# A change to a kernel

A Trainium2 kernel in raw Bass. Each change is traced through the code before it is run; then its result is given, and at the end why.

## The inputs

The reference program's inputs, by name, type and shape:

~~~text
x: float32 [4, 256, 256]
itok_BxS_13_99985: int32 [4, 256]
ctx_2048: float32 [4, 256, 256]
L0_ffn_gate_cp: float32 [2033]
L0_ffn_up_cp: float32 [2033]
L0_ffn_down_cp: float32 [2033]
L1_xattn_Wq: float32 [256, 256]
L1_xattn_bq: float32 [256]
L1_xattn_Wkv: float32 [256, 512]
L1_xattn_bkv: float32 [512]
L1_xattn_Wp: float32 [256, 256]
L1_xattn_bp: float32 [256]
L1_ffn_sw1: float32 [128, 256]
L1_ffn_swg: float32 [128, 256]
L1_ffn_sw2: float32 [256, 128]
L1_ffn_rw1: float32 [16, 128, 64]
L1_ffn_rwg: float32 [16, 128, 64]
L1_ffn_rw2: float32 [16, 64, 128]
L1_ffn_Wg: float32 [16, 256]
L1_ffn_Wdown: float32 [64, 256]
L1_ffn_Wup: float32 [256, 64]
L1_ffn_biases: float32 [16]
~~~

## The kernel

This version passes the check below. Parts that the changes do not touch are left out, as marked.

~~~python
import math
from contextlib import ExitStack
import numpy as np
import concourse.bass as bass
from concourse import mybir
FP32, FP32R, BF16 = mybir.dt.float32, mybir.dt.float32r, mybir.dt.bfloat16
I32, U16, U8 = mybir.dt.int32, mybir.dt.uint16, mybir.dt.uint8
ACT, ALU, AX = mybir.ActivationFunctionType, mybir.AluOpType, mybir.AxisListType
P = 128
T, D = 1024, 256
NT, NK = T // P, D // P
HALF = 512
NE0 = 4
VOCAB = 12500
INTER = 1024
NC = INTER // P
NCP = int(INTER * D / 128.9)
# ... lines 18 to 22 left out
RING = 4
def spline_tables():
    n = T * D
    t = np.linspace(0.0, NCP - 1.0, n, dtype=np.float64)
    seg = np.clip(np.floor(t).astype(np.int64), 0, NCP - 2).reshape(INTER, 2, P)
    step = (NCP - 1.0) / (n - 1)
    i = np.arange(INTER)
    first = 127 * (i // 64) + 2 * (i % 64)
    cr = 0.5 * np.array([[0, -1, 2, -1], [2, 0, -5, 3], [0, 1, 4, -3], [0, 0, -1, 1]], np.float64)
    a = np.zeros((4, 4, 2, 2, INTER))
    for c in range(2):
        middle = (256.0 * i + 128.0 * c + 63.5) * step
        for side in range(2):
            g = middle - (first - 1 + c + side)
            for q in range(4):
# ... lines 38 to 52 stand in the diff
    return b.astype(np.uint32).view(np.float32)
class Chain:
    def __init__(self, eng, sem):
        self.eng, self.sem, self.n, self.loop = eng, sem, 0, 0
# ... lines 57 to 66 left out
def schedule():
    order = [("norm", 0, n) for n in range(4)]
    order += [("z", j) for j in range(3)] + [("spline", 0)]
    for j in range(16):
# ... lines 71 to 73 left out
        if 1 + j < 12:
            order.append(("spline", 1 + j))
# ... lines 76 to 88 left out
BANKS = {"spline": 2, "gu": 2, "y": 0}
ORDER = schedule()
FIRST, _n = {}, 0
for _entry in ORDER:
    FIRST[_entry] = _n
# ... lines 94 to 96 left out
KV = range(FIRST[("key", 0)], FIRST[("key", 0)] + 8)
ATTENTION = ORDER.index(("query", 3)) + 1
def drained(n):
    return n + 1 if n < KV[0] else n + 1 - len(KV)
def build(nc, x, ident, ctx_t, tok, cpw, table, stacked, upper, wq, bq, wkv, bkv, bv_t, wp, bp,
# ... lines 102 to 104 left out
    wrow = nc.dram_tensor("router_rows", (NE, T), FP32, kind="Internal").ap()
    es = ExitStack()
    with es:
        limit = nc.sbuf_usable_end
        at = {"": (nc.sbuf_base + 63) // 64 * 64}
        def place(region, name, shape, dt):
            size = int(np.prod(shape[1:])) * {FP32: 4, FP32R: 4, I32: 4, BF16: 2, U16: 2, U8: 1}[dt]
            offset = at[region]
            at[region] = offset + (size + 63) // 64 * 64
            assert at[region] <= limit, (name, at[region], limit)
            return nc.alloc_sbuf_tensor_at(name, shape, dt, offset=offset)
# ... lines 116 to 119 left out
        hh = place("", "hh", [P, NK, T], FP32R)
        hl = place("", "hl", [P, NK, T], FP32R)
        idf = place("", "idf", [P, P], FP32)
        idb = place("", "idb", [P, P], BF16)
        NH = 3
        gate_s = [place("", f"gate_s{n}", [P, HALF], FP32) for n in range(NH)]
        prod = [place("", f"prod{n}", [P, HALF], FP32) for n in range(NH)]
        ph = [place("", f"ph{n}", [P, HALF], FP32R) for n in range(NH)]
        pl = [place("", f"pl{n}", [P, HALF], FP32R) for n in range(NH)]
# ... lines 129 to 139 left out
        base = at[""]
        at["A"] = base
        ch = place("A", "ch", [P, NK, T], FP32R)
        cl = place("A", "cl", [P, NK, T], FP32R)
        wkvh = place("A", "wkvh", [P, NK, 2 * D], FP32R)
        wkvl = place("A", "wkvl", [P, NK, 2 * D], FP32R)
        w3h = [place("A", f"w3h{m}", [P, NK, T], FP32R) for m in range(2)]
        w3l = [place("A", f"w3l{m}", [P, NK, T], FP32R) for m in range(2)]
        at["S"] = at["A"]
        dnh = place("A", "dnh", [P, NC, D], FP32R)
        dnl = place("A", "dnl", [P, NC, D], FP32R)
# ... lines 151 to 166 stand in the diff
        ks = place("K", "ks", [P, NT * HEADS], FP32)
        krs = place("K", "krs", [P, NT * HEADS], FP32)
        vround = place("K", "vround", [P, NK, T], BF16)
        at["B"] = base
# ... lines 171 to 178 left out
        qT = [place("B", f"qT{n}", [P, T], BF16) for n in range(2)]
        kT = [place("B", f"kT{n}", [P, T], BF16) for n in range(2)]
        pu = [place("B", f"pu{n}", [P, T], U16) for n in range(4)]
        pT = [place("B", f"pT{n}", [P, T], BF16) for n in range(4)]
# ... lines 183 to 188 left out
        at["C"] = at["B"]
# ... lines 190 to 219 left out
        at["D"] = base
        xlh = place("D", "xlh", [P, T], FP32R)
        xll = place("D", "xll", [P, T], FP32R)
# ... lines 223 to 227 left out
        wT = place("D", "wT", [NE, T], FP32)
        wb = [place("D", f"wb{n}", [P, T], FP32) for n in range(2)]
        sq = [place("D", f"sq{n}", [P, HALF], FP32)[:, :] for n in range(4)]
        hp = [place("D", f"hp{n}", [P, HALF], FP32)[:, :] for n in range(4)]
        eh = [place("D", f"eh{n}", [P, HALF], FP32R)[:, :] for n in range(4)]
        el = [place("D", f"el{n}", [P, HALF], FP32R)[:, :] for n in range(4)]
        (ah, sh_h), (al, sh_l), res = (hh[:, 0, :], hh[:, 1, :]), (hl[:, 0, :], hl[:, 1, :]), xn
        assert at["D"] <= at["B"], (at["D"], at["B"])
        psum = es.enter_context(nc.psum_tensor("psum", [P, 8, HALF], FP32))
        bank = [psum[:, n, :] for n in range(8)]
        scores = [psum[:, 2 * n:2 * n + 2, :].rearrange("p b k -> p (b k)") for n in range(3)]
        turned = bank[6].bitcast(BF16)
        mixed = bank[7][:, 0:P]
        S = {n: sem(n) for n in (
            "x_in", "ident_in", "identb", "ctx_in", "tok_in", "cp_in", "tab_in", "side_in", "wkv_in", "wq_in", "moe_in",
            "e1_in", "wrow_out", "wb_in0", "wb_in1", "stage_in", "stage_out", "out_done",
# ... lines 244 to 250 stand in the diff
            "o_high", "moe_high", "moe_low", "e1_low", "latent_high", "latent_low",
            "probs", "weights", "squared", "scaled", "expert_high", "expert_low", "expert_sum",
            "acc_high", "acc_low", "res_ready")}
        block = es.enter_context(nc.Block())
        def half(ap, n):
            return ap[:, n * HALF:(n + 1) * HALF]
        def plain(ap):
# ... lines 258 to 264 stand in the diff
        tile_slot = [(1 + t + (t > 5)) % 3 for t in range(NT)]
        prep_slot = (1 + 6) % 3
        assert (NT + 1) % 3 == 0
        PAIR_STEPS = 2 * (NT + 2)
# ... lines 269 to 282 left out
        def _(sp):
            def load(dst, src, name):
                sp.dma_start(dst, src).then_inc(S[name], 16)
            def row(v, n):
                return v.rearrange("(a d) -> a d", a=1).broadcast_to((P, n))
            for n in range(2):
# ... lines 289 to 305 stand in the diff
            load(wpraw[:, :, :], wp.rearrange("(k p) n -> p k n", p=P), "moe_in")
            load(bpb[:, :], row(bp, D), "moe_in")
            load(swraw[:, :, 0, :], swg_t.rearrange("(k p) n -> p k n", p=P), "moe_in")
            load(swraw[:, :, 1, :], sw1_t.rearrange("(k p) n -> p k n", p=P), "moe_in")
            load(s2raw[:, :], sw2_t, "moe_in")
            load(wgraw[:, :, :], wg_t.rearrange("(k p) n -> p k n", p=P), "moe_in")
            for n in range(2):
                load(wdraw[:, :, n * LAT:(n + 1) * LAT], wdown_t.rearrange("(k p) n -> p k n", p=P), "moe_in")
                load(wuraw[n * LAT:(n + 1) * LAT, :], wup_t, "moe_in")
            load(biasb[:, :], row(biases, NE), "moe_in")
            load(e2raw[:, :, :], rw2_t, "moe_in")
            for n in range(2):
                for m, w in ((0, rwg_t), (1, rw1_t)):
                    load(e1raw[n * LAT:(n + 1) * LAT, :, m, :], w, "e1_in")
            sp.wait_ge(S["drained"], drained(FIRST[("wturn", 1)]))
            sp.dma_start(wrow, wT[:, :]).then_inc(S["wrow_out"], 16)
            sp.wait_ge(S["wrow_out"], 16)
            def spread(e, n, first):
                if not first:
                    sp.wait_ge(S["scaled"], 2 * (e - 1))
                sp.dma_start(wb[n][:, :], wrow[bass.ds(e, 1), :].broadcast_to((P, T))).then_inc(S[f"wb_in{n}"], 16)
            spread(0, 0, True)
            spread(1, 1, True)
            with sp.Fori(1, NE // 2) as i:
                spread(2 * i, 0, False)
                spread(2 * i + 1, 1, False)
            for n in range(4):
                sp.wait_ge(S["res_ready"], n + 1)
                sp.dma_start(out_v[:, 2 * n:2 * n + 2, :], res[:, 2 * n:2 * n + 2, :]).then_inc(S["out_done"], 16)
            sp.wait_ge(S["out_done"], 64)
# ... lines 336 to 346 stand in the diff
                if k == 0:
# ... lines 348 to 375 stand in the diff
                                       bk[:, :].unsqueeze(1).broadcast_to((P, NT, D)),
                                       ALU.add).then_inc(S["k_biased"], 1)
            kg = kraw[:, :, :].rearrange("p t (h d) -> p (t h) d", d=HD)
            for step, factor in ((1, krs), (2, ks)):
                pool.wait_ge(S["k_scales"], step)
                pool.tensor_tensor(kg, kg, factor[:, :].unsqueeze(2).broadcast_to((P, NT * HEADS, HD)),
                                   ALU.mult).then_inc(S["k_steps"], 1)
# ... lines 383 to 387 left out
            for n in range(2):
                pool.memset(xq[n][:, :, :], 0.0).then_inc(S["zeroed"], 1)
                pool.memset(xk[n][:, :, :], 0.0).then_inc(S["zeroed"], 1)
            pool.memset(qint[:, :, D:], 0.0).then_inc(S["zeroed"], 1)
# ... lines 392 to 398 stand in the diff
                if not first:
                    pool.wait_ge(S["prepped"], h - 1)
                    pool.wait_ge(S["exped"], 8 * (h - 1))
                pool.tensor_copy(xq[n][:, :, 0:3 * HD].rearrange("p t (r d) -> p t r d", r=3),
                                 qint[:, :, bass.ds(h * HD, HD)].unsqueeze(2)
                                 .broadcast_to((P, NT, 3, HD))).then_inc(S["built"], 1)
# ... lines 405 to 411 left out
            pool.wait_ge(S["moe_in"], MOE_LOADS)
            pool.tensor_tensor(X[:, :, :], X[:, :, :], bpb[:, :].unsqueeze(1).broadcast_to((P, NT, D)),
                               ALU.add).then_inc(S["bp_added"], 1)
            def low(dst_ap, raw, high, n, name):
                pool.wait_ge(S["moe_high"], n)
                pool.tensor_tensor(dst_ap, raw, plain(high), ALU.subtract).then_inc(S[name], 1)
            low(wpl[:, :, :], wpraw[:, :, :], wph[:, :, :], 1, "moe_low")
            low(swl[:, :, :, :].rearrange("p k m n -> p (k m n)"), swraw[:, :, :, :].rearrange("p k m n -> p (k m n)"),
                swh[:, :, :, :].rearrange("p k m n -> p (k m n)"), 2, "moe_low")
            low(s2l[:, :], s2raw[:, :], s2h[:, :], 3, "moe_low")
            low(wgl[:, :, :], wgraw[:, :, :], wgh[:, :, :], 4, "moe_low")
            low(wdl[:, :, :], wdraw[:, :, :], wdh[:, :, :], 5, "moe_low")
            low(wul[:, :], wuraw[:, :], wuh[:, :], 6, "moe_low")
            low(e2[:, :, 1, :], e2raw[:, :, :], e2[:, :, 0, :], 7, "moe_low")
# ... lines 426 to 428 left out
            for g in range(4):
                rows = e1[LAT:P, 4 * g:4 * g + 4, :, :].rearrange("p e m n -> p (e m n)")
                low(rows, e1raw[LAT:P, 4 * g:4 * g + 4, :, :].rearrange("p e m n -> p (e m n)"), rows, 8 + g, "e1_low")
# ... lines 432 to 436 left out
            def scale(k, e, u, first):
                if u % 2 == 0:
                    pool.wait_ge(S[f"wb_in{u // 2}"], 8 * (e - u // 2) + 16)
                pool.wait_ge(S["drained"], drained(MOE0) + 2 * k + 1)
                pool.tensor_tensor(hp[u], hp[u], half(wb[u // 2][:, :], u % 2), ALU.mult).then_inc(S["scaled"], 1)
            expert_halves(pool, scale)
        @block.scalar
        def _(act):
            def copy(o, i, name, **k):
                act.activation(o, i, ACT.Copy, **k).then_inc(S[name], 1)
# ... lines 447 to 459 stand in the diff
                act.wait_ge(S["drained"], product_done(j))
                if j >= NH:
                    act.wait_ge(S["low_ready"], j - NH + 1)
                    act.wait_ge(S["summed"], j - NH + 1)
                copy(ph[j % NH][:, :], prod[j % NH][:, :], "high_ready")
            def root(layer):
                act.wait_ge(S["variance"], layer + 1)
                if layer == 0:
                    act.wait_ge(S["zeroed"], 1)
                act.activation(std[:, :], mv[:, :, 1], ACT.Sqrt, bias=eps[:, :]).then_inc(S["std_ready"], 1)
            def gates(j, n, func):
                act.wait_ge(S["filled"], n + 1)
                if j >= NH:
                    act.wait_ge(S["drained"], product_done(j - NH))
                act.activation(gate_s[j % NH][:, :], bank[n % RING], func).then_inc(S["activated"], 1)
            def norm_highs(entry):
                n, q = FIRST[entry], entry[2]
                act.wait_ge(S["filled"], n + 1)
                copy(half(hh[:, q % 2, :], q // 2), bank[n % RING], "norm_high")
            root(0)
            controls(0)
            for entry in ORDER[:ATTENTION]:
                kind, n = entry[0], FIRST[entry]
                if kind == "norm":
                    layer, q = entry[1:]
                    if q == 0 and layer:
                        root(layer)
                        if layer == 2:
                            act.wait_ge(S["wq_in"], 32)
                            copy(wqh[:, :, :], wqraw[:, :, :], "wq_high")
                    norm_highs(entry)
                elif kind in ("z", "gu"):
                    j = entry[1]
                    gates(j, n, ACT.Silu)
                    if 0 < j < 16:
                        highs(j - 1)
                    if j >= 15:
# ... lines 497 to 509 stand in the diff
                        act.wait_ge(S["mask_ready"], 3)
                    copy(*piece(k, True), "piece_high")
                    if k == 2:
                        act.wait_ge(S["wkv_in"], 48)
                        copy(wkvh[:, :, :], wkvraw[:, :, :], "wkv_high")
                elif kind in ("key", "value"):
                    q = entry[1]
# ... lines 517 to 523 stand in the diff
                        act.activation(half(vt[:, q // 2, :], q % 2), bank[n % RING], ACT.Identity,
                                       bias=bv[:, q // 2:q // 2 + 1]).then_inc(S["kv_plain"], 1)
            act.wait_ge(S["moe_in"], MOE_LOADS)
            copy(wph[:, :, :], wpraw[:, :, :], "moe_high")
            copy(swh[:, :, :, :].rearrange("p k m n -> p (k m n)"), swraw[:, :, :, :].rearrange("p k m n -> p (k m n)"),
                 "moe_high")
            copy(s2h[:, :], s2raw[:, :], "moe_high")
            copy(wgh[:, :, :], wgraw[:, :, :], "moe_high")
            copy(wdh[:, :, :], wdraw[:, :, :], "moe_high")
            copy(wuh[:, :], wuraw[:, :], "moe_high")
            copy(e2[:, :, 0, :], e2raw[:, :, :], "moe_high")
            def key_turn(h, n):
                act.wait_ge(S["prepped"], h + 1)
                copy(kT[n][:, :], bank[2 * prep_slot + 1].bitcast(BF16), "kT_ready")
# ... lines 538 to 551 left out
            def evac_scalar(g, t, fresh):
# ... lines 553 to 555 left out
                copy(pT[t % 4][:, :], turned.bitcast(U16), "evac_a")
            act.wait_ge(S["prepped"], 1)
            copy(kT[0][:, :], bank[2 * prep_slot + 1].bitcast(BF16), "kT_ready")
            head_scalar(0, 0, True, 0)
            act.wait_ge(S["e1_in"], 64)
            for g in range(4):
                copy(e1[:, 4 * g:4 * g + 4, :, :].rearrange("p e m n -> p (e m n)"),
# ... lines 563 to 568 left out
            for q in range(4):
                n = FIRST[("oturn", q)]
                act.wait_ge(S["filled"], n + 1)
                copy(half(hh[:, q % 2, :], q // 2), bank[n % RING], "o_high", scale=sv[:, q % 2:q % 2 + 1])
# ... lines 573 to 576 left out
            for q in range(2):
                n = FIRST[("latent", q)]
                act.wait_ge(S["filled"], n + 1)
                copy(half(xlh[:, :], q), bank[n % RING], "latent_high")
            n = FIRST[("router", 0)]
            act.wait_ge(S["filled"], n + 1)
            act.activation(prob[:, :, :].rearrange("p t e -> p (t e)"), bank[n % RING][:, 0:P], ACT.Sigmoid)\
               .then_inc(S["probs"], 1)
            for q in range(2):
# ... lines 586 to 588 left out
                act.activation(gate_s[j % NH][:, :], gate_s[j % NH][:, :], ACT.Square).then_inc(S["squared"], 1)
            act.wait_ge(S["filled"], FIRST[("gu", 33)] + 2)
            for q in range(2):
                act.wait_ge(S["drained"], drained(FIRST[("gu", 32 + q)] + 1))
                copy(half(sh_h, q), prod[(32 + q) % NH][:, :], "high_ready")
            def rectify(k, u, first):
                act.wait_ge(S["filled"], MOE0 + 2 * k + 1)
                if not first:
                    act.wait_ge(S["drained"], drained(MOE0) + 2 * (k - 4) + 1)
                act.activation(sq[u], bank[(MOE0 + 2 * u) % RING], ACT.Relu).then_inc(S["act_own"], 1)
# ... lines 599 to 615 left out
        def _(dve):
            own = Chain(dve, S["vec_own"])
            def sub(o, a, b, name, k=1):
                dve.tensor_tensor(o, plain(a), plain(b), ALU.subtract).then_inc(S[name], k)
            def norm(layer):
                if layer == 0:
                    dve.wait_ge(S["x_in"], 32)
# ... lines 623 to 630 left out
                for t in range(NT):
                    dve.tensor_scalar(xn[:, t, :], X[:, t, :], mv[:, t, 0:1], rstd[:, t:t + 1],
                                      ALU.subtract, ALU.mult).then_inc(S["norm_ready"], 1)
            def norm_lows(entry):
                n, (layer, q) = FIRST[entry], entry[1:]
                dve.wait_ge(S["norm_high"], 4 * layer + q + 1)
                sub(half(hl[:, q % 2, :], q // 2), bank[n % RING], half(hh[:, q % 2, :], q // 2), "drained")
            def product(j, n, b):
                if j < 16:
                    dve.wait_ge(S["masked"], j + 1)
                elif j < 32:
                    dve.wait_ge(S["activated"], j + 1)
                    dve.wait_ge(S["filled"], n + 2)
                else:
                    dve.wait_ge(S["squared"], j - 31)
                    dve.wait_ge(S["filled"], n + 2)
                if j >= NH:
                    dve.wait_ge(S["high_ready"], j - NH + 1)
                    dve.wait_ge(S["low_ready"], j - NH + 1)
                dve.tensor_tensor(prod[j % NH][:, :], gate_s[j % NH][:, :], bank[b % RING],
                                  ALU.mult).then_inc(S["drained"], 1 + b - n)
            def lows(j):
                dve.wait_ge(S["high_ready"], j + 1)
                if j >= NH:
                    dve.wait_ge(S["summed"], j - NH + 1)
                sub(pl[j % NH][:, :], prod[j % NH][:, :], ph[j % NH][:, :], "low_ready")
# ... lines 657 to 664 left out
            def masks():
                dve.wait_ge(S["tok_in"], 16)
# ... lines 667 to 669 left out
                own.wait()
                dve.tensor_scalar(mask[0][:, :], mask[1][:, :], -1.0, 1.0, ALU.mult, ALU.add).then_inc(S["mask_ready"], 1)
                dve.wait_ge(S["mask_ready"], 1)
                for e in range(1, NE0 - 1):
# ... lines 674 to 683 stand in the diff
                dve.wait_ge(S["k_biased"], 1)
                own.link(dve.tensor_reduce(kmax[:, :], kg, AX.X, ALU.max, apply_absolute_value=True))
                own.link(dve.tensor_scalar(ks[:, :], kmax[:, :], 1.0 / 127.0, 1e-8, ALU.mult, ALU.max))
                dve.reciprocal(krs[:, :], ks[:, :]).then_inc(S["k_scales"], 1)
# ... lines 688 to 690 left out
                own.link(dve.tensor_scalar(sv[:, :], sv[:, :], 1.0 / 127.0, 1e-8, ALU.mult, ALU.max))
# ... lines 692 to 696 left out
                for part in range(3):
                    if part < NK:
                        k = part
                        own.link(dve.tensor_scalar(vt[:, k, :], vt[:, k, :], rsv[:, k:k + 1], MAGIC, ALU.mult, ALU.add))
# ... lines 701 to 706 left out
            dve.wait_ge(S["ctx_high"], 1)
            sub(cl[:, :, :], craw[:, :, :], ch[:, :, :], "ctx_low")
            kv = key_value_steps()
            for entry in ORDER[:ATTENTION]:
                kind, n = entry[0], FIRST[entry]
                if kind == "norm":
                    layer, q = entry[1:]
                    if q == 0 and layer:
                        add_sums(layer - 1)
                        norm(layer)
                        if layer == 2:
                            dve.wait_ge(S["wq_high"], 1)
                            sub(wql[:, :, :], wqraw[:, :, :], wqh[:, :, :], "wq_low")
                    norm_lows(entry)
                    if q == 3 and layer == 0:
                        masks()
# ... lines 723 to 731 stand in the diff
                    j = entry[1]
                    product(j, n, n + 1)
                    lows(j)
                    next(kv, None)
                elif kind == "spline":
# ... lines 737 to 752 stand in the diff
                elif kind == "vturn":
                    k = entry[1]
                    if k == 0:
                        for _ in kv:
                            pass
                    dve.wait_ge(S["filled"], n + 1)
                    dve.tensor_copy(vint[:, :, k * P:(k + 1) * P],
                                    bank[n % RING].bitcast(BF16).rearrange("p (t d) -> p t d", t=NT))\
                       .then_inc(S["drained"], 1)
                elif kind == "query":
                    q = entry[1]
                    t2 = slice(2 * q, 2 * q + 2)
                    qf = qraw[:, t2, :].rearrange("p t d -> p (t d)")
# ... lines 766 to 772 stand in the diff
                    dve.wait_ge(S["drained"], drained(n))
                    own.link(dve.tensor_reduce(qmax[:, t2, :], qg.rearrange("p (t h) d -> p t h d", t=2),
                                               AX.X, ALU.max, apply_absolute_value=True))
                    own.link(dve.tensor_scalar(qs[:, t2, 0:HEADS], qmax[:, t2, :], 0.25 / 127.0, 1e-8, ALU.mult, ALU.max))
                    own.mark(dve.tensor_scalar(nqs[:, t2, 0:HEADS], qs[:, t2, 0:HEADS], -1.0, None, ALU.mult))
                    own.link(dve.reciprocal(qrs[:, t2, :], qs[:, t2, 0:HEADS]))
                    own.link(dve.tensor_scalar(qrs[:, t2, :], qrs[:, t2, :], 0.25, None, ALU.mult))
                    own.link(dve.tensor_tensor(qg, qg, qrs[:, t2, :].rearrange("p t h -> p (t h)").unsqueeze(2)
                                               .broadcast_to((P, 2 * HEADS, HD)), ALU.mult))
# ... lines 782 to 792 left out
            def head_output(h, n):
                dve.wait_ge(S["mix_done"], 8 * h + 8)
                dve.tensor_tensor(O[:, :, bass.ds(h * HD, HD)], mixed.rearrange("p (t d) -> p t d", t=NT),
                                  rz[n][:, :].unsqueeze(2).broadcast_to((P, NT, HD)), ALU.mult).then_inc(S["head_out"], 1)
            def head_vector(h, n, first, g0):
                begin = first and n == 0
                dve.wait_ge(S["built"], 4 * h + 4)
                for t in range(NT):
# ... lines 801 to 812 left out
                    dve.tensor_scalar(smax[t % 4][:, 1:2], smax[t % 4][:, 0:1], nqsh[n][:, t:t + 1], LOG255,
                                      ALU.mult, ALU.add).then_inc(S["maxed"], 1)
# ... lines 815 to 834 left out
            for q in range(4):
                n = FIRST[("oturn", q)]
                dve.wait_ge(S["o_high"], q + 1)
                dve.scalar_tensor_tensor(half(hl[:, q % 2, :], q // 2), bank[n % RING], sv[:, q % 2:q % 2 + 1],
                                         plain(half(hh[:, q % 2, :], q // 2)), ALU.mult, ALU.subtract).then_inc(S["drained"], 1)
            dve.wait_ge(S["bp_added"], 1)
            for q in range(4):
                n = FIRST[("proj", q)]
                dve.wait_ge(S["filled"], n + 1)
                o = X[:, 2 * q:2 * q + 2, :].rearrange("p t d -> p (t d)")
                dve.tensor_tensor(o, o, bank[n % RING], ALU.add).then_inc(S["drained"], 1)
            dve.wait_ge(S["drained"], drained(FIRST[("proj", 3)]))
# ... lines 847 to 849 left out
            for q in range(2):
                n = FIRST[("latent", q)]
                dve.wait_ge(S["latent_high"], q + 1)
                sub(half(xll[:, :], q), bank[n % RING], half(xlh[:, :], q), "drained")
            def stage_in(e, n, first):
                if not first:
                    dve.wait_ge(S["filled"], MOE0 + 4 * (e - 1))
# ... lines 857 to 881 left out
            dve.tensor_tensor(prob[:, :, :], prob[:, :, :], psum8[:, :].unsqueeze(2).broadcast_to((P, NT, NE)),
                              ALU.mult).then_inc(S["drained"], 1)
# ... lines 884 to 890 left out
            for q in range(2):
                n = FIRST[("wturn", q)]
                dve.wait_ge(S["filled"], n + 1)
                dve.tensor_copy(half(wT[:, :], q), bank[n % RING][0:NE, :]).then_inc(S["drained"], 1)
            def hidden(k, u, first):
                dve.wait_ge(S["squared"], 2 + k + 1)
                dve.wait_ge(S["filled"], MOE0 + 2 * k + 2)
# ... lines 898 to 900 left out
                dve.tensor_tensor(hp[u], sq[u], bank[(MOE0 + 2 * u + 1) % RING], ALU.mult).then_inc(S["drained"], 2)
# ... lines 902 to 920 left out
            for q in range(4):
                dve.wait_ge(S["filled"], FINAL0 + q + 1)
                o = (slice(None), slice(2 * q, 2 * q + 2), slice(None))
                dve.tensor_tensor(res[o].rearrange("p t d -> p (t d)"), X[o].rearrange("p t d -> p (t d)"),
                                  bank[(FINAL0 + q) % RING], ALU.add).then_inc(S["res_ready"], 1)
        @block.tensor
        def _(pe):
            def free(n, count=1):
                for b in range(n, n + count):
                    if b >= RING:
# ... lines 931 to 933 left out
                        else:
                            pe.wait_ge(S["drained"], drained(last))
# ... lines 936 to 944 left out
            def normal(k, h):
                return both(hh, hl, ALL, k, cols(h * HALF, HALF))
            def norm_turns(entry, src):
                n, q = FIRST[entry], entry[-1]
                free(n)
                k, h = q % 2, q // 2
                for t in range(4):
                    mm = pe.transpose(bank[n % RING][:, t * P:(t + 1) * P], src[:, 4 * h + t, k * P:(k + 1) * P], idf[:, :])
                mm.then_inc(S["filled"], 1)
            def projected(n, o_lhs, o_rhs, extra=None):
                free(n)
                for t in range(2):
                    o = bank[n % RING][:, t * D:(t + 1) * D]
                    for k in range(NK):
                        mm = mm3(o, o_lhs(k, t), o_rhs(k), k == 0, k == NK - 1)
                mm.then_inc(S["filled"], 1)
# ... lines 961 to 968 left out
            def hidden_parts(j):
                return lambda t: both(ph[j % NH], pl[j % NH], ALL, cols(t * P))
            pe.wait_ge(S["ident_in"], 16)
            for entry in ORDER[:ATTENTION]:
                kind, n = entry[0], FIRST[entry]
# ... lines 974 to 977 left out
                elif kind == "z":
# ... lines 979 to 982 left out
                    if j < 2:
                        pe.wait_ge(S["drained"], drained(FIRST[("norm", 0, 2 * h + 1)]))
                    free(n)
                    for k in range(NK):
                        mm = mm3(bank[n % RING], both(ch, cl, ALL, k, cols(e * D + f * P)), normal(k, h), k == 0, k == 1)
                    mm.then_inc(S["filled"], 1)
                elif kind == "y":
                    j = entry[1]
                    if j < 16:
                        e, f = j // 4, j // 2 % 2
                        sums(j, hidden_parts(j), both(ch, cl, ALL, f, cols(e * D, D)), j < 2, j >= 14)
# ... lines 994 to 1006 stand in the diff
                    for m in range(2):
                        for k in range(NK):
                            mm = mm3(bank[(n + m) % RING], both(w3h[m], w3l[m], ALL, k, cols(c * P)), normal(k, h), k == 0, k == 1)
                        mm.then_inc(S["filled"], 1)
                elif kind == "spline":
# ... lines 1012 to 1022 stand in the diff
                    if q == 0:
                        pe.wait_ge(S["wkv_low"], 1)
                    projected(n, lambda k, t: both(ch, cl, ALL, k, cols((2 * q + t) * P)),
                              lambda k: both(wkvh, wkvl, ALL, k, cols(0, D)))
                elif kind == "value":
                    q = entry[1]
                    free(n)
                    for k in range(NK):
                        mm = mm3(bank[n % RING], both(wkvh, wkvl, ALL, k, cols(D + q // 2 * P)),
                                 both(ch, cl, ALL, k, cols(q % 2 * HALF, HALF)), k == 0, k == 1)
                    mm.then_inc(S["filled"], 1)
                elif kind == "vturn":
# ... lines 1035 to 1037 left out
                    pe.wait_ge(S["identb"], 1)
                    for t in range(NT):
                        mm = pe.transpose(bank[n % RING].bitcast(BF16)[:, t * P:(t + 1) * P],
                                          vround[:, k, t * P:(t + 1) * P], idb[:, :])
                    mm.then_inc(S["filled"], 1)
                elif kind == "query":
# ... lines 1044 to 1046 left out
                    if q % 2 == 0:
                        pe.wait_ge(S["drained"], drained(FIRST[("norm", 2, q + 1)]))
# ... lines 1049 to 1098 left out
            pe.wait_ge(S["drained"], drained(FIRST[("query", 3)]))
# ... lines 1100 to 1117 left out
            for q in range(4):
                n = FIRST[("proj", q)]
                if q % 2 == 0:
                    pe.wait_ge(S["drained"], drained(FIRST[("oturn", q + 1)]))
# ... lines 1122 to 1125 left out
            for h in range(2):
                n = FIRST[("latent", h)]
                pe.wait_ge(S["drained"], drained(FIRST[("norm", 3, 2 * h + 1)]))
# ... lines 1129 to 1131 left out
                mm.then_inc(S["filled"], 1)
            n = FIRST[("router", 0)]
            free(n)
            for t in range(NT):
                for k in range(NK):
                    mm = mm3(bank[n % RING][:, t * NE:(t + 1) * NE], both(hh, hl, ALL, k, cols(t * P)), both(wgh, wgl, ALL, k),
                             k == 0, k == 1)
            mm.then_inc(S["filled"], 1)
            for h in range(2):
                n = FIRST[("gu", 32 + h)]
                free(n, 2)
                for m in range(2):
                    for k in range(NK):
                        mm = mm3(bank[(n + m) % RING], both(swh, swl, ALL, k, m), normal(k, h), k == 0, k == 1)
                    mm.then_inc(S["filled"], 1)
            for q in range(2):
                n = FIRST[("wturn", q)]
                free(n)
                pe.wait_ge(S["drained"], drained(FIRST[("router", 0)]))
                for t in range(4):
                    mm = pe.transpose(bank[n % RING][0:NE, t * P:(t + 1) * P], prob[:, 4 * q + t, :], idf[:, :])
                mm.then_inc(S["filled"], 1)
            def gates_ups(k, e, u, first):
                if u % 2 == 0:
                    pe.wait_ge(S["stage_in"], e + 1)
                for m in range(2):
                    pe.wait_ge(S["drained"], drained(MOE0) + 2 * k + m - RING)
                    o = bank[(MOE0 + 2 * u + m) % RING]
                    pe.matmul(o, e1s[u // 2][:, m, :], half(xlh[:, :], u % 2), start=True, stop=False)
                    pe.matmul(o, e1s[u // 2][:, m, :], half(xll[:, :], u % 2), start=False, stop=True).then_inc(S["filled"], 1)
# ... lines 1162 to 1177 left out
            for q in range(4):
                n = FINAL0 + q
                pe.wait_ge(S["drained"], drained(n - RING))
                for t in range(2):
                    tile = cols((2 * q + t) * P)
                    o = bank[n % RING][:, t * D:(t + 1) * D]
                    mm3(o, both(sh_h, sh_l, ALL, tile), both(s2h, s2l, ALL), True, False)
                    mm = mm3(o, both(ah, al, ALL, tile), both(wuh, wul, ALL), False, True)
                mm.then_inc(S["filled"], 1)
def kernel(**inputs):
    import concourse.bacc as bacc
    from concourse.bass_utils import run_bass_kernel_spmd as run
    a = {k: np.asarray(v) for k, v in inputs.items()}
    turned = lambda v: np.ascontiguousarray(np.swapaxes(v, -1, -2))
# ... lines 1192 to 1199 stand in the diff
        "x": np.ascontiguousarray(a["x"].reshape(T, D)),
        "ident": np.eye(P, dtype=np.float32),
        "ctx_t": turned(a["ctx_2048"].reshape(T, D)),
        "tok": np.ascontiguousarray(a["itok_BxS_13_99985"].reshape(T)),
        "cpw": cpw, "table": table, "stacked": stacked, "upper": np.ascontiguousarray(upper),
        "wq": a["L1_xattn_Wq"], "bq": a["L1_xattn_bq"], "wkv": a["L1_xattn_Wkv"], "bkv": a["L1_xattn_bkv"],
        "bv_t": turned(a["L1_xattn_bkv"][D:].reshape(NK, P)),
# ... lines 1207 to 1215 left out
    out = nc.dram_tensor("out", (T, D), FP32, kind="ExternalOutput").ap()
    build(nc, out=out, **args)
    r = run(nc, [{f"in_{n}": v for n, v in arrays.items()}], core_ids=[0])
    return r.results[0]["out"].reshape(a["x"].shape)
~~~

## The check

Each version is built for the chip and then run in the instruction-level simulator with its race detector on. The run must end, and the outputs must be finite and agree with the reference within bounds. A version can fail by a data race, a semaphore race, a deadlock, NaN or inf, wrong values, a read of memory that it has not written, or a refusal by the build. The simulator fills memory that was never written with NaN and refuses most reads of bytes that still belong to an earlier tile.

## Change 1, to the kernel above

~~~diff
--- before.py
+++ after.py
@@ -38,15 +38,19 @@
                 for p in range(q, 4):
                     a[:, q, side, c] += cr[:, p, None] * math.comb(p, q) * g ** (p - q)
     u = ((np.arange(P) - 63.5) * step)[None, :] ** np.arange(4)[:, None]
-    u16 = np.tile(u, (4, 1)).astype(np.float32)
-    high = round_12(u16)
+    high = round_12(np.tile(u, (4, 1)).astype(np.float32))
     low = round_12((np.tile(u, (4, 1)) - high).astype(np.float32))
-    stacked = np.zeros((P, P), np.float32)
-    stacked[0:16], stacked[16:32], stacked[32:48], stacked[48:64] = high, low, high, low
+    stacked = np.zeros((2, 2, 2, 16, P), np.float32)
+    by_side = np.zeros((P, 2, P), np.float32)
+    for side in range(2):
+        stacked[:] = 0.0
+        stacked[:, side, 0], stacked[:, side, 1] = high, low
+        by_side[:, side] = stacked.reshape(P, P)
     upper = (seg - (first[:, None, None] - 1 + np.arange(2)[None, :, None])).transpose(2, 1, 0)
     assert upper.min() == 0 and upper.max() == 1
-    table = np.tile(a.reshape(16, 4, INTER), (4, 1, 1)).astype(np.float32)
-    return table, stacked, upper.astype(np.int32)
+    by_row = a.reshape(16, 2, 2, INTER).transpose(1, 0, 2, 3)
+    table = np.broadcast_to(by_row[None, :, None], (2, 2, 2, 16, 2, INTER)).reshape(P, 2, INTER).astype(np.float32)
+    return table, by_side, upper.astype(np.int32)
 def round_12(x):
     b = x.view(np.uint32).astype(np.uint64)
     b = (b + 0x7FF + ((b >> 12) & 1)) & 0xFFFFF000
@@ -151,16 +155,15 @@
         craw = place("S", "craw", [P, NK, T], FP32)
         wkvraw = place("S", "wkvraw", [P, NK, 2 * D], FP32)
         toki = place("S", "toki", [P, T], I32)
-        wraw = [place("A", f"wraw{n}", [P, HALF], FP32) for n in range(2)]
         side = place("A", "side", [P, 2, T], I32)
-        u_raw = prod[NH - 1][:, 0:P]
-        u_r = place("A", "u_r", [P, P], FP32R)
+        u_raw = prod[NH - 1][:, 0:2 * P]
+        u_r = place("A", "u_r", [P, 2, P], FP32R)
         mask = [place("A", f"mask{e}", [P, T], BF16) for e in range(NE0)]
         at["K"] = at["A"]
-        cps = place("A", "cps", [64, 3, T], FP32)
-        tab = place("A", "tab", [64, 4, T], FP32)
-        df = [place("A", f"df{n}", [64, HALF], FP32) for n in range(2)]
-        dst = [place("A", f"dst{n}", [P, HALF], FP32R) for n in range(4)]
+        cps = [place("A", f"cps{n}", [P, 2, T], FP32) for n in range(2)]
+        tab = place("A", "tab", [P, 2, T], FP32)
+        df = [place("A", f"df{n}", [P, HALF], FP32) for n in range(2)]
+        dst = [place("A", f"dst{n}", [P, HALF], FP32R) for n in range(2)]
         kraw = place("K", "kraw", [P, NT, D], FP32)
         vt = place("K", "vt", [P, NK, T], FP32)
         kmax = place("K", "kmax", [P, NT * HEADS], FP32)
@@ -244,7 +247,7 @@
             "zeroed", "filled", "drained", "vec_own", "act_own", "summed", "residual",
             "variance", "std_ready", "norm_ready", "norm_high", "ctx_high", "ctx_low", "mask_ready",
             "activated", "masked", "high_ready", "low_ready",
-            "control", "control_high", "control_low", "piece_raw", "piece_high", "piece_low",
+            "control", "control_high", "control_low", "selected", "piece_high",
             "kv_plain", "k_biased", "k_scales", "k_steps", "k_ready", "v_round", "wkv_high", "wkv_low",
             "wq_high", "wq_low", "bp_added", "q_ready", "built", "prepped", "qT_ready", "kT_ready",
             "scored", "maxed", "exped", "turn_done", "evac_v", "evac_a", "mix_done", "head_out",
@@ -258,7 +261,7 @@
             return ap.bitcast(FP32) if ap.dtype == FP32R else ap
         def piece(k, high):
             m, c, h = k // 4, k // 2 % 2, k % 2
-            raw = wraw[k % 2][:, :]
+            raw = bank[FIRST[("spline", k)] % RING]
             if m < 2:
                 return half((w3h if high else w3l)[m][:, c, :], h), raw
             return (dnh if high else dnl)[:, c::2, h * P:(h + 1) * P], raw.rearrange("p (x q) -> p q x", q=4)
@@ -289,17 +292,17 @@
                 load(X[:, 4 * n:4 * n + 4, :], x_v[:, 4 * n:4 * n + 4, :], "x_in")
             load(craw[:, :, :], ctx_t.rearrange("(k p) t -> p k t", p=P), "ctx_in")
             load(idf[:, :], ident, "ident_in")
-            load(u_raw, stacked, "tab_in")
+            load(u_raw, stacked.rearrange("k s p -> k (s p)"), "tab_in")
             load(tab[:, :, :], table, "tab_in")
-            load(cps[:, :, :], cpw[0], "cp_in")
+            load(cps[0][:, :, :], cpw[0], "cp_in")
             load(toki[:, :], row(tok, T), "tok_in")
             load(side[:, :, :], upper, "side_in")
             load(wkvraw[:, :, :], wkv.rearrange("(k p) n -> p k n", p=P), "wkv_in")
             load(bk[:, :], row(bkv[0:D], D), "wkv_in")
             load(bv[:, :], bv_t, "wkv_in")
-            for m in range(1, 3):
-                sp.wait_ge(S["control"], 8 * m)
-                load(cps[:, :, :], cpw[m], "cp_in")
+            load(cps[1][:, :, :], cpw[1], "cp_in")
+            sp.wait_ge(S["control"], 4)
+            load(cps[0][:, :, :], cpw[2], "cp_in")
             sp.wait_ge(S["residual"], 2)
             load(wqraw[:, :, :], wq.rearrange("(k p) n -> p k n", p=P), "wq_in")
             load(bqb[:, :], row(bq, D), "wq_in")
@@ -336,11 +339,7 @@
         @block.gpsimd
         def _(pool):
             pool.memset(eps[:, :], EPS).then_inc(S["zeroed"], 1)
-            pool.wait_ge(S["zeroed"], 1)
-            for n in range(4):
-                pool.memset(dst[n][64:P, :].bitcast(FP32), 0.0).then_inc(S["zeroed"], 1)
             pool.wait_ge(S["ident_in"], 16)
-            pool.wait_ge(S["zeroed"], 5)
             pool.tensor_copy(idb[:, :], idf[:, :]).then_inc(S["identb"], 1)
             def control(k):
                 m, c, h = k // 4, k // 2 % 2, k % 2
@@ -348,28 +347,23 @@
                     pool.wait_ge(S["tab_in"], 32)
                 if k % 4 == 0:
                     pool.wait_ge(S["cp_in"], 16 * (m + 1))
-                for s in range(2):
-                    n = 2 * k + s
-                    if n >= 2:
-                        pool.wait_ge(S["control_low"], n - 1)
-                    pool.tensor_tensor(df[n % 2][:, :], half(tab[:, 2 * s + c, :], h),
-                                       half(cps[:, c + s, :], h), ALU.mult).then_inc(S["control"], 1)
-            pool.wait_ge(S["identb"], 1)
+                if k >= 2:
+                    pool.wait_ge(S["control_low"], k - 1)
+                pool.tensor_tensor(df[k % 2][:, :], half(tab[:, c, :], h), half(cps[m % 2][:, c, :], h),
+                                   ALU.mult).then_inc(S["control"], 1)
             control(0)
+            control(1)
             for entry in ORDER[:ATTENTION]:
                 if entry[0] == "z":
                     j = entry[1]
                     if j == 0:
                         pool.wait_ge(S["mask_ready"], 3)
                     pool.wait_ge(S["activated"], j + 1)
-                    pool.wait_ge(S["control"], 2 * (1 + max(0, min(11, j - 2))))
                     pool.tensor_tensor(gate_s[j % NH][:, :], gate_s[j % NH][:, :],
                                        half(mask[j // 4][:, :], j % 2), ALU.mult).then_inc(S["masked"], 1)
-                elif entry[0] == "spline" and entry[1] + 1 < 12:
-                    pool.wait_ge(S["masked"], min(16, 3 + entry[1]))
-                    control(entry[1] + 1)
+                elif entry[0] == "spline" and entry[1] + 2 < 12:
+                    control(entry[1] + 2)
                 elif entry == ("norm", 1, 0):
-                    pool.wait_ge(S["control"], 24)
                     pool.wait_ge(S["kv_plain"], 4)
                     pool.wait_ge(S["wkv_in"], 48)
                     pool.tensor_tensor(kraw[:, :, :], kraw[:, :, :],
@@ -392,7 +386,7 @@
             pool.memset(kparts[:, :, :, D:], 0.0).then_inc(S["zeroed"], 1)
             pool.memset(qs[:, :, HEADS:], 0.0).then_inc(S["zeroed"], 1)
             pool.memset(nqs[:, :, HEADS:], 0.0).then_inc(S["zeroed"], 1)
-            pool.wait_ge(S["zeroed"], 13)
+            pool.wait_ge(S["zeroed"], 9)
             pool.wait_ge(S["k_ready"], 3)
             pool.wait_ge(S["q_ready"], 4)
             def head(h, n, first):
@@ -447,13 +441,12 @@
             act.wait_ge(S["ctx_in"], 16)
             copy(ch[:, :, :], craw[:, :, :], "ctx_high")
             act.wait_ge(S["tab_in"], 32)
-            copy(u_r[:, :], u_raw, "ctx_high")
+            copy(u_r[:, :, :].rearrange("p s n -> p (s n)"), u_raw, "ctx_high")
             def controls(k):
-                for n in (2 * k, 2 * k + 1):
-                    act.wait_ge(S["control"], n + 1)
-                    if n >= 4:
-                        act.wait_ge(S["filled"], FIRST[("spline", k - 2)] + 2)
-                    copy(dst[n % 4][0:64, :], df[n % 2][:, :], "control_high")
+                act.wait_ge(S["control"], k + 1)
+                if k >= 2:
+                    act.wait_ge(S["filled"], FIRST[("spline", k - 2)] + 2)
+                copy(dst[k % 2][:, :], df[k % 2][:, :], "control_high")
             def product_done(j):
                 return drained(FIRST[("z", j)] if j < 16 else FIRST[("gu", j)] + 1)
             def highs(j):
@@ -497,13 +490,9 @@
                         highs(j)
                 elif kind == "spline":
                     k = entry[1]
-                    act.wait_ge(S["filled"], n + 1)
-                    if k >= 2:
-                        act.wait_ge(S["piece_low"], k - 1)
-                    copy(wraw[k % 2][:, :], bank[n % RING], "piece_raw")
                     if k + 1 < 12:
                         controls(k + 1)
-                    act.wait_ge(S["drained"], drained(n + 1))
+                    act.wait_ge(S["selected"], k + 1)
                     if k == 8:
                         act.wait_ge(S["ctx_low"], 1)
                         act.wait_ge(S["wkv_low"], 1)
@@ -517,7 +506,7 @@
                     act.wait_ge(S["filled"], n + 1)
                     if kind == "key":
                         if q == 0:
-                            act.wait_ge(S["control_low"], 24)
+                            act.wait_ge(S["control_low"], 12)
                             act.wait_ge(S["filled"], FIRST[("spline", 11)] + 2)
                         copy(kraw[:, 2 * q:2 * q + 2, :].rearrange("p t d -> p (t d)"), bank[n % RING], "kv_plain")
                     else:
@@ -674,10 +663,9 @@
                     sub(mask[e][:, :], mask[e][:, :], mask[e + 1][:, :], "mask_ready")
                     dve.wait_ge(S["mask_ready"], 1 + e)
             def control_lows(k):
-                for n in (2 * k, 2 * k + 1):
-                    dve.wait_ge(S["control_high"], n + 1)
-                    d = dst[n % 4][32:64, :]
-                    sub(d, df[n % 2][32:64, :], d, "control_low")
+                dve.wait_ge(S["control_high"], k + 1)
+                d = dst[k % 2][P // 2:, :]
+                sub(d, df[k % 2][P // 2:, :], d, "control_low")
             def key_value_steps():
                 kg = kraw[:, :, :].rearrange("p t (h d) -> p (t h) d", d=HD)
                 kf = kraw[:, :, :].rearrange("p t d -> p (t d)")
@@ -723,9 +711,9 @@
                         control_lows(0)
                 elif kind == "z":
                     j = entry[1]
-                    product(j, n, n)
                     if j:
                         lows(j - 1)
+                    product(j, n, n)
                     if j == 15:
                         lows(j)
                 elif kind == "gu":
@@ -737,16 +725,15 @@
                     k = entry[1]
                     if k == 0:
                         dve.wait_ge(S["side_in"], 16)
-                    dve.wait_ge(S["piece_raw"], k + 1)
                     dve.wait_ge(S["filled"], n + 2)
                     c, h = k // 2 % 2, k % 2
-                    dve.copy_predicated(wraw[k % 2][:, :], half(side[:, c, :], h),
-                                        bank[(n + 1) % RING]).then_inc(S["drained"], 2)
+                    dve.copy_predicated(bank[n % RING], half(side[:, c, :], h),
+                                        bank[(n + 1) % RING]).then_inc(S["selected"], 1)
                     if k + 1 < 12:
                         control_lows(k + 1)
                     dve.wait_ge(S["piece_high"], k + 1)
                     o, raw = piece(k, False)
-                    sub(o, raw, piece(k, True)[0], "piece_low")
+                    sub(o, raw, piece(k, True)[0], "drained", 2)
                     if k == 2:
                         dve.wait_ge(S["wkv_high"], 1)
                         sub(wkvl[:, :, :], wkvraw[:, :, :], wkvh[:, :, :], "wkv_low")
@@ -766,7 +753,7 @@
                     qg = qraw[:, t2, :].rearrange("p t (h d) -> p (t h) d", d=HD)
                     if q == 0:
                         dve.wait_ge(S["wq_in"], 32)
-                        dve.wait_ge(S["zeroed"], 13)
+                        dve.wait_ge(S["zeroed"], 9)
                     dve.wait_ge(S["filled"], n + 1)
                     dve.tensor_tensor(qraw[:, t2, :], bank[n % RING].rearrange("p (t d) -> p t d", t=2),
                                       bqb[:, :].unsqueeze(1).broadcast_to((P, 2, D)), ALU.add).then_inc(S["drained"], 1)
@@ -994,13 +981,13 @@
                     else:
                         if j == 16:
                             pe.wait_ge(S["residual"], 1)
-                            pe.wait_ge(S["piece_low"], 12)
+                            pe.wait_ge(S["drained"], drained(FIRST[("spline", 11)] + 1))
                         sums(j, hidden_parts(j), both(dnh, dnl, ALL, (j - 16) // 2), j < 18, j >= 30)
                 elif kind == "gu":
                     j = entry[1]
                     c, h = (j - 16) // 2, j % 2
                     if j == 16:
-                        pe.wait_ge(S["piece_low"], 8)
+                        pe.wait_ge(S["drained"], drained(FIRST[("spline", 7)] + 1))
                     if j < 18:
                         pe.wait_ge(S["drained"], drained(FIRST[("norm", 1, 2 * h + 1)]))
                     free(n, 2)
@@ -1012,11 +999,10 @@
                     k = entry[1]
                     if k == 0:
                         pe.wait_ge(S["ctx_high"], 2)
-                        pe.wait_ge(S["zeroed"], 5)
                     free(n, 2)
+                    pe.wait_ge(S["control_low"], k + 1)
                     for s in range(2):
-                        pe.wait_ge(S["control_low"], 2 * k + s + 1)
-                        pe.matmul(bank[(n + s) % RING], u_r[:, :], dst[(2 * k + s) % 4][:, :],
+                        pe.matmul(bank[(n + s) % RING], u_r[:, s, :], dst[k % 2][:, :],
                                   start=True, stop=True).then_inc(S["filled"], 1)
                 elif kind == "key":
                     q = entry[1]
@@ -1192,8 +1178,8 @@
     by_input = lambda v: np.ascontiguousarray(v.transpose(2, 0, 1))
     table, stacked, upper = spline_tables()
     i = np.arange(INTER)
-    k = np.arange(64) % 16 // 4
-    at = (127 * (i // 64) + 2 * (i % 64))[None, None, :] + (np.arange(3) - 1)[None, :, None] + (k - 1)[:, None, None]
+    side, k = np.arange(P)[:, None, None] // 32 % 2, np.arange(P)[:, None, None] % 16 // 4
+    at = (127 * (i // 64) + 2 * (i % 64))[None, None, :] + np.arange(2)[None, :, None] + side - 1 + k - 1
     at = np.clip(at, 0, NCP - 1)
     cpw = np.stack([a[f"L0_ffn_{m}_cp"][at] for m in ("gate", "up", "down")])
     arrays = {
~~~

### Trace

1. The hunks in order:
 - `spline_tables`: stationary rows become [copy, side, u high/low, 16], and the table becomes (128, 2, 1024).
 - Placement: `wraw` goes; `u_r` is [P,2,P]; `cps` becomes two buffers; `tab` and `df` are reshaped, and `dst` goes from four buffers to two; K starts lower.
 - Semaphores: `piece_raw`, `piece_low` go, `selected` comes. `piece` takes its raw data from PSUM.
 - SP: `cps[1]` is loaded at once, `cps[0]` reloaded after `control` 4.
 - Pool: four memsets go, one product per k, control runs two ahead, `zeroed` 13 becomes 9.
 - ACT: one copy per k, no `wraw` copy, waits on `selected`.
 - DVE: one low per k, `lows` before `product`, `copy_predicated` into PSUM, `drained` +2 moves to the final subtract.
 - PE: `u_r[:, s, :]` against `dst[k % 2]`. Host: `at` gains side.

2. Do rows agree? Partition = 64·copy + 32·side + 16·(u high/low) + r, r = 4·tap + power. `by_row` is (side,16,c,INTER), broadcast to the same order. The host index is c + side − 1 + tap − 1, the old `c + s` column. `dst` rows 0..63 hold the high part, 64..127 the low part. Each side's matmul has zero weights for the other side, so the four products are kept. Values agree.

3. Space: from `wraw` to the last `dst`, without `side` and `mask`, the old sum is 4096+512+12288+16384+4096+8192 = 45568 bytes, the new one 1024+16384+8192+4096+4096 = 33792. Region A shrinks. K starts 3584 bytes lower. `kraw` (8192) now covers `cps[0]` and `vt` covers `cps[1]`; the key copy waits `S["control_low"], 12`, which follows `control(11)`. The extent of B against the lowered K is in left-out lines, so nothing is concluded from it.

4. Does removal of the memsets leave unwritten bytes? `df` and `dst` are written on all 128 partitions by the Pool product and by the ACT copy. Remaining `zeroed` increments: eps 1, xq/xk 4, qint, kparts, qs, nqs 4, total 9. The new constant matches.

5. Reuse of `df` and `dst`. At k=0 and 1 both slots are fresh. At k=2 Pool waits `control_low` 1: DVE has read df[0], and ACT read it before that through `control_high` 1. ACT waits `filled` for spline 0 plus 2, so both matmuls have read dst[0]. At k=11 Pool waits `control_low` 10, and ACT waits for spline 9. The low subtract has both SBUF inputs starting at partition 64, one quadrant. These hold.

6. Is the PSUM select legal and ordered? Mask is in SBUF, data in bank n+1, output fp32 in bank n: one tensor input from PSUM, and a 4-byte write. For spline 0, n=7 gives banks 3 and 0. `filled` ≥ n+2 precedes the select; `selected` ≥ k+1 precedes the ACT read; `piece_high` ≥ k+1 precedes the DVE subtract; only then does `drained` rise by 2, so PE cannot reclaim either bank early. For k ≥ 8 both views are [P,4,128]. The next matmul has `start=True`, so DVE's inability to alter written bits does no harm.

7. Can the moved work deadlock? DVE at spline k signals `selected`, then waits `control_high` k+2. ACT issued `controls(k + 1)` before its wait on `selected`. Its Pool product was issued at Pool's spline k−1, needing only `control_low` k, which DVE gives at spline k−1 or earlier. Spline 0 uses `control(1)` from the prologue, spline 10 is served by `control(11)` from spline 9. At z(j), the new early `lows(j - 1)` needs ACT `highs(j - 1)`, which follows `gates(j)` and product j−1; neither needs product j. No cycle appears.

8. Now the SP loads. Formerly the second load sat behind `sp.wait_ge(S["control"], 8 * m)`, with m=1; those eight products themselves followed Pool's wait for `cp_in` 16, so the first transfer had completed. Now SP issues `load(cps[0][:, :, :], cpw[0], "cp_in")`, then toki, side, wkvraw, bk and bv, then `load(cps[1][:, :, :], cpw[1], "cp_in")`. No wait stands between them. Pool's `control(0)` executes `pool.wait_ge(S["cp_in"], 16 * (m + 1))` with m=0, hence threshold 16.

9. Can threshold 16 be met without `cps[0]` complete? Each load contributes 16 in total, one per finishing engine. The Trainium skill's DMA page says completion is not FIFO per issuing engine, and that two in-flight DMAs sharing one semaphore can satisfy the earlier threshold with the later one's increments. For example 15 from the first and 1 from the second give 16, with part of `cps[0]` not landed. Being on one SP queue supplies no order.

10. Does another Pool wait rescue it? `tab_in` ≥ 32 collects both its transfers, but says nothing of `cps[0]`. `ident_in` likewise. The wait at 16 is the only cover for the first read of `cps[0]`, and either load's increments can meet it.

11. Later thresholds: the third load follows `control` ≥ 4, so products 0..3 have finished reading `cps[0]` and the overwrite itself has a guard. `control(4)` waits `cp_in` ≥ 32, while the second load may still be in flight beside the third; products 0..3 never waited for the second. The same ambiguity recurs there. `control(8)` waits 48, the full total, which is sound. Other grouped names with several loads in flight, `x_in` 32, `tab_in` 32, `wkv_in` 48, `wq_in` 32, `e1_in` 64, wait for their totals; `cp_in` 16 is the partial wait.

12. Ranking: the first fault met is the `cp_in` wait at 16, then the one at 32. An unordered read of `cps[0]` is its consequence, but the ambiguous wait comes first. Table layout, PSUM select and reuse are ordered. The forecast is a semaphore race on `cp_in`; the doubt is whether the detector treats same-queue transfers as completing in order.

Verdict before the run: it fails with a semaphore race (chance of passing: 22 in 100).

### Result

The version failed with a semaphore race.

~~~text
SemaphoreRace: Pool (I-290) waits for semaphore $105 cp_in >= 16, which can be met by SP (I-212) (incremented it to 16) and also by SP (I-218) (incremented it to 32): on hardware the wait may pass after either.
~~~

## Trying a fix

Steps 8 to 11 found it: SP I-212 is the `cps[0]` load, I-218 the `cps[1]` load, and Pool I-290 the wait at 16 in `control(0)`. One semaphore per buffer cures that wait and its threshold 32 twin, keeping the early load.

~~~diff
--- before.py
+++ after.py
@@ -243,5 +243,5 @@
         mixed = bank[7][:, 0:P]
         S = {n: sem(n) for n in (
-            "x_in", "ident_in", "identb", "ctx_in", "tok_in", "cp_in", "tab_in", "side_in", "wkv_in", "wq_in", "moe_in",
+            "x_in", "ident_in", "identb", "ctx_in", "tok_in", "cp_in0", "cp_in1", "tab_in", "side_in", "wkv_in", "wq_in", "moe_in",
             "e1_in", "wrow_out", "wb_in0", "wb_in1", "stage_in", "stage_out", "out_done",
             "zeroed", "filled", "drained", "vec_own", "act_own", "summed", "residual",
@@ -295,5 +295,5 @@
             load(u_raw, stacked.rearrange("k s p -> k (s p)"), "tab_in")
             load(tab[:, :, :], table, "tab_in")
-            load(cps[0][:, :, :], cpw[0], "cp_in")
+            load(cps[0][:, :, :], cpw[0], "cp_in0")
             load(toki[:, :], row(tok, T), "tok_in")
             load(side[:, :, :], upper, "side_in")
@@ -301,7 +301,7 @@
             load(bk[:, :], row(bkv[0:D], D), "wkv_in")
             load(bv[:, :], bv_t, "wkv_in")
-            load(cps[1][:, :, :], cpw[1], "cp_in")
+            load(cps[1][:, :, :], cpw[1], "cp_in1")
             sp.wait_ge(S["control"], 4)
-            load(cps[0][:, :, :], cpw[2], "cp_in")
+            load(cps[0][:, :, :], cpw[2], "cp_in0")
             sp.wait_ge(S["residual"], 2)
             load(wqraw[:, :, :], wq.rearrange("(k p) n -> p k n", p=P), "wq_in")
@@ -347,5 +347,5 @@
                     pool.wait_ge(S["tab_in"], 32)
                 if k % 4 == 0:
-                    pool.wait_ge(S["cp_in"], 16 * (m + 1))
+                    pool.wait_ge(S[f"cp_in{m % 2}"], 16 * (m // 2 + 1))
                 if k >= 2:
                     pool.wait_ge(S["control_low"], k - 1)
~~~

`cp_in0` reaches 16 only through the first load; its second load follows `control` 4, hence the wait at 16, and `control(8)` waits for 32. `cp_in1` counts one load. The printed name count returns to that before the change. What remains is a second fault hidden by the first, most likely in the PSUM select or where the lowered K region meets left-out B tiles; that lowers the chance moderately. Chance of passing: 77 in 100.

The patched version passed the check.

The run confirms that the printed wait was the fault met and that no other fault showed behind it; the threshold 32 wait, which the message does not name, was mended with it and not tested alone, and the patched version was not run on a chip. The patch cures the fault: each buffer's count stands for its own loads. It costs one semaphore and gives up no overlap and no part of the change.

## Why change 1 failed

The Trainium skill's DMA page gives the rule that decides the case: the engines of one transfer finish independently, completion is not FIFO per issuing engine, and its remedy is one semaphore per slot in flight. A wait for the full total of the loads that share a name, such as `x_in` 32, is sound without it.

Before the change, `sp.wait_ge(S["control"], 8 * m)` kept the second load behind products that Pool made only after the first load had been counted.

A chip could be harmed: Pool could multiply by parts of `cps[0]` that have not landed.

The trace in hindsight. The forecast was right. Step 9 decided it, on the ground laid in step 8: both loads in flight, threshold 16, no FIFO completion.

One false statement stands in step 11: "`cp_in` 16 is the partial wait". The wait at 32 is partial too, against a total of 48, as that step's own account of the second and third loads shows. In step 7, "needing only `control_low` k" is too strong: `control(4)` and `control(8)` also wait for `cp_in`. The loads behind those waits depend on no product later than 3, so its finding of no cycle stands.

Step 3 left region B open because its lines are left out. The patched version passes with the same layout, selection into PSUM and moved waits, which settles that question and bears out the conclusions of steps 4 to 7, for the simulator only. The detector doubt in step 12 is settled: one SP queue gave no order.

To carry over. When a change lets a second load be issued before the first is awaited, check whether both increment one semaphore: a wait below the total of the loads in flight names no particular load, even when one queue issues them.
